# Number of filler matmuls the Tensor engine issues in the routing phase, before the count/rank matmuls and before the slot matmuls

A Trainium2 kernel in raw Bass, reviewed for correctness before it was run.

## The reference

~~~python
import numpy as np
import jax
import jax.numpy as jnp
def _softmax(x, axis=-1):
    return jax.nn.softmax(x, axis=axis)
def _gelu(x):
    return jax.nn.gelu(x, approximate=True)
def _silu(x):
    return jax.nn.silu(x)
def _sigmoid(x):
    return jax.nn.sigmoid(x)
def _layernorm(x, axis=-1, eps=1e-05):
    m = jnp.mean(x, axis=axis, keepdims=True)
    v = jnp.var(x, axis=axis, keepdims=True)
    return (x - m) / jnp.sqrt(v + eps)
def _scatter_add(tgt, idx, src, axis=0):
    return tgt.at[idx].add(src)
def _segment_sum(src, seg, n):
    return jax.ops.segment_sum(src, seg, n)
kernel_name = 'mk_flamingo_gated_d1_seqx_r8_90b618'
def setup_inputs(seed: int=0):
    np.random.seed(seed)
    _w = jnp.asarray
    def _rec_inputs():
        import jax
        import jax.numpy as jnp
        _rk = jax.random.key(seed)
        x = 0.0003765 + 1 * jax.random.normal(jax.random.fold_in(_rk, 1), (8, 128, 256), jnp.float32)
        _lenS = 128 - jax.random.randint(jax.random.fold_in(_rk, 7), (8,), 0, max(1, 128 // 4) + 1, jnp.int32)
        _lenS2 = 128 - jax.random.randint(jax.random.fold_in(_rk, 8), (8,), 0, max(1, 128 // 4) + 1, jnp.int32)
        _ctx_2048P = jax.random.normal(jax.random.fold_in(_rk, 11), (8, 16, 256), jnp.float32)
        _ctx_2048c = jax.random.dirichlet(jax.random.fold_in(_rk, 511), 0.3 * jnp.ones((16,), jnp.float32), (8, 128))
        _ctx_2048t = jnp.einsum('bsk,bkd->bsd', _ctx_2048c, _ctx_2048P)
        _ctx_2048t = _ctx_2048t * jax.lax.rsqrt(jnp.mean(jnp.square(_ctx_2048t)) + 1e-12) * 0.953939
        ctx_2048 = -0.000292821 + 1.00034 * (_ctx_2048t + 0.3 * jax.random.normal(jax.random.fold_in(_rk, 611), (8, 128, 256), jnp.float32))
        _g = jax.random.normal(jax.random.fold_in(_rk, 9001), (2, 1), jnp.float32)
        _g = jnp.sign(_g) * jnp.maximum(jnp.abs(_g), 1.0) + (_g == 0) * 1.0
        g_xattn = _g[0]
        g_ffn = _g[1]
        return (x, ctx_2048, g_xattn, g_ffn)
    x, ctx_2048, g_xattn, g_ffn = _rec_inputs()
    def _L0_xattn_setup():
        import jax, jax.numpy as jnp
        import numpy as np
        key = jax.random.key(seed)
        k1, k2, k3, k4, k5 = jax.random.split(key, 5)
        B, D_MODEL, L = (2, 128, 256)
        HEAD_DIM = 8
        H = D_MODEL // HEAD_DIM
        return {'k': jax.random.normal(k1, (B, D_MODEL, L), dtype=jnp.float32), 'v': jax.random.normal(k2, (B, D_MODEL, L), dtype=jnp.float32), 'q': jax.random.normal(k3, (B, D_MODEL, L), dtype=jnp.float32), 'ssm_kernel': jax.random.normal(k4, (H, L), dtype=jnp.float32), 'D': jax.random.normal(k5, (H,), dtype=jnp.float32), 'head_dim': HEAD_DIM}
    _L0_xattn_all = _L0_xattn_setup()
    _L0_xattn_in = {k: v for k, v in _L0_xattn_all.items() if k in ('ssm_kernel', 'D')}
    del _L0_xattn_all
    def _L0_ffn_setup():
        import jax, jax.numpy as jnp
        import numpy as np
        H, I, E = (256, 512, 8)
        B, S = (2, 256)
        key = jax.random.key(seed)
        ks = jax.random.split(key, 5)
        scale = 0.02
        return {'hidden_states': jax.random.normal(ks[0], (B, S, H), dtype=jnp.float32), 'router_w': jax.random.normal(ks[1], (H, E), dtype=jnp.float32) * scale, 'gate_w': jax.random.normal(ks[2], (E, H, I), dtype=jnp.float32) * scale, 'up_w': jax.random.normal(ks[3], (E, H, I), dtype=jnp.float32) * scale, 'down_w': jax.random.normal(ks[4], (E, I, H), dtype=jnp.float32) * scale}
    _L0_ffn_all = _L0_ffn_setup()
    _L0_ffn_in = {k: v for k, v in _L0_ffn_all.items() if k in ('router_w', 'gate_w', 'up_w', 'down_w')}
    del _L0_ffn_all
    return {'x': x, 'ctx_2048': ctx_2048, 'g_xattn': g_xattn, 'g_ffn': g_ffn, 'L0_xattn_ssm_kernel': _L0_xattn_in['ssm_kernel'], 'L0_xattn_D': _L0_xattn_in['D'], 'L0_ffn_router_w': _L0_ffn_in['router_w'], 'L0_ffn_gate_w': _L0_ffn_in['gate_w'], 'L0_ffn_up_w': _L0_ffn_in['up_w'], 'L0_ffn_down_w': _L0_ffn_in['down_w']}
def reference(x, ctx_2048, g_xattn, g_ffn, L0_xattn_ssm_kernel, L0_xattn_D, L0_ffn_router_w, L0_ffn_gate_w, L0_ffn_up_w, L0_ffn_down_w):
    import jax
    import jax.numpy as jnp
    def _L0_xattn_ref(k, v, q, ssm_kernel, D, head_dim):
        import jax, jax.numpy as jnp
        import numpy as np
        B, HD, L = k.shape
        H = HD // head_dim
        fft_size = 2 * L
        k_ = k.reshape(B, H, head_dim, L)
        v_ = v.reshape(B, H, head_dim, L)
        q_ = q.reshape(B, H, head_dim, L)
        kv = jnp.einsum('bhil,bhjl->bijhl', k_, v_)
        kv_f = jnp.fft.rfft(kv, n=fft_size)
        kernel_f = jnp.fft.rfft(ssm_kernel, n=fft_size)
        y = jnp.fft.irfft(kv_f * kernel_f, n=fft_size)[..., :L]
        out = y + kv * D[None, None, None, :, None]
        out = jnp.einsum('bijhl,bhil->bjhl', out, q_)
        out = jnp.transpose(out, (0, 2, 1, 3)).reshape(B, H * head_dim, L)
        return out.astype(k.dtype)
    def _L0_ffn_ref(hidden_states, router_w, gate_w, up_w, down_w):
        import jax, jax.numpy as jnp
        import numpy as np
        H, I, E = (256, 512, 8)
        B, S = (2, 256)
        hidden_shape = hidden_states.shape
        x = hidden_states.reshape(-1, hidden_shape[-1])
        route = jax.nn.sigmoid(x @ router_w)
        max_ind = jnp.argmax(route, axis=1)
        max_prob = jnp.take_along_axis(route, max_ind[:, None], axis=1)
        out = jnp.zeros_like(x)
        num_experts = gate_w.shape[0]
        for e in range(num_experts):
            mask = (max_ind == e)[:, None]
            h = jax.nn.silu(x @ gate_w[e]) * (x @ up_w[e])
            out = out + jnp.where(mask, h @ down_w[e], 0.0)
        out = out * max_prob
        return out.reshape(hidden_shape)
    x = x + jnp.tanh(g_xattn[0]) * _L0_xattn_ref(ctx_2048, ctx_2048, _layernorm(x, axis=-1), L0_xattn_ssm_kernel, L0_xattn_D, 8)
    x = x + jnp.tanh(g_ffn[0]) * _L0_ffn_ref(_layernorm(x, axis=-1), L0_ffn_router_w, L0_ffn_gate_w, L0_ffn_up_w, L0_ffn_down_w)
    return x
_drawn_inputs = setup_inputs
def setup_inputs(seed=0):
    import zlib
    import numpy as np
    out = dict(_drawn_inputs(seed))
    spreads = {}
    factors = {'L0_ffn_router_w': 8.0, 'L0_ffn_gate_w': 8.0, 'L0_ffn_up_w': 8.0, 'L0_ffn_down_w': 8.0}
    for name, (base, spread) in spreads.items():
        noise = np.random.default_rng([zlib.crc32(name.encode()), seed]).standard_normal(out[name].shape)
        drawn = base * np.exp(spread * noise) if base else spread * noise
        out[name] = jnp.asarray(drawn.astype(out[name].dtype))
    for name, factor in factors.items():
        out[name] = (out[name] * factor).astype(out[name].dtype)
    return out
~~~

## The kernel before

This version passed the check below.

~~~python
import concourse.bass as bass
from concourse import mybir
from contextlib import ExitStack
def flamingo_gated_block(nc: bass.Bass, x, ctx, g_xattn, g_ffn, conv_kernel, conv_skip,
                         router_w, gate_w, up_w, down_w, out):
    fp32 = mybir.dt.float32
    bf16 = mybir.dt.bfloat16
    f16 = mybir.dt.float16
    i32 = mybir.dt.int32
    ALU = mybir.AluOpType
    ACT = mybir.ActivationFunctionType
    AX = mybir.AxisListType
    P = 128
    B, C, L = x.shape
    H = conv_kernel.shape[0]
    D = C // H
    LB = L // P
    PAIRS = D * D
    NP = PAIRS * B
    E, _, F = gate_w.shape
    KD = L // P
    KF = F // P
    N = B * C
    FULL = N // P
    NBLK = FULL + E - 1
    TURNS = (NBLK - 1) // 2
    SURE = (FULL - 2) // 2
    assert FULL % 2 == 0 and NBLK == 2 * TURNS + 1
    EPS = 1e-5
    TR = 4
    MEAN, RSTD, COEF = L, L + 1, L + 2
    ROW = L + 3
    SKIP = 4 * N
    stack = ExitStack()
    with stack:
        def sb(name, shape, dt=fp32):
            return stack.enter_context(nc.sbuf_tensor(name, shape, dt))
        def sem(name):
            return stack.enter_context(nc.semaphore(name))
        wg = sb("wg", [P, E, KD, F])
        wu = sb("wu", [P, E, KD, F])
        wd = sb("wd", [P, E, KF, L])
        wr = sb("wr", [P, KD, E])
        xcs = sb("xcs", [P, max(2 * B * L, NBLK * ROW)])
        xs = xcs[:, 0:B * L].rearrange("p (b l) -> p b l", b=B)
        cs = xcs[:, B * L:2 * B * L].rearrange("p (b l) -> p b l", b=B)
        xb = xcs[:, 0:NBLK * ROW].rearrange("p (s r) -> p s r", r=ROW)
        kT = sb("kT", [P, H, LB, D, B])
        qT = sb("qT", [P, H, LB, D, B])
        x2T = kT[:, :, :, :, :].rearrange("p h a d b -> p (h a d b)").rearrange("p (b k c) -> p b k c", b=B, k=KD)
        toep = sb("toep", [P, H, L])
        ring = sb("ring", [P, (TR + 2) * LB * NP])
        kv = ring[:, 0:TR * LB * NP].rearrange("p (t a i j b) -> p t a i j b", t=TR, a=LB, i=D, j=D)
        prod = ring[:, TR * LB * NP:].rearrange("p (t a i j b) -> p t a i j b", t=2, a=LB, i=D, j=D)
        att = sb("att", [P, LB, H, D, B])
        qn = att[:, :, :, :, :].rearrange("p a h j b -> p (a h j b)").rearrange("p (b l) -> p b l", b=B)
        xrow = sb("xrow", [P, B, ROW])
        kpad = sb("kpad", [H, P + L])
        conv_k = sb("conv_k", [H, L])
        skip = sb("skip", [H, 1])
        ident = sb("ident", [P, P])
        tri = sb("tri", [P, P], bf16)
        ones = sb("ones", [P, P], bf16)
        ones_f = sb("ones_f", [P, P])
        wrc = sb("wrc", [P, KD, E])
        gates = sb("gates", [P, 2])
        spare = sb("spare", [P, 1])
        tanhs = sb("tanhs", [P, 2])
        stats = sb("stats", [P, 2, B, 6])
        mv = sb("mv", [P, 2, B, 2])
        std = sb("std", [P, 2, B])
        rstd = sb("rstd", [P, 2, B])
        shift = sb("shift", [P, B])
        k_thr = sb("k_thr", [P, NBLK + 1])
        e_score = sb("e_score", [P, E])
        row_num = sb("row_num", [P, P])
        token = sb("token", [P, B])
        turn_row = sb("turn_row", [P, 2, TURNS])
        tri_e = sb("tri_e", [P, E, E])
        z = sb("z", [P, B, E])
        enz = sb("enz", [P, B, E])
        low = sb("low", [P, B])
        top = sb("top", [P, B])
        cand = sb("cand", [P, B, E])
        topc = sb("topc", [P, B])
        oh = sb("oh", [P, B, E], bf16)
        cmpb = sb("cmpb", [P, E, FULL])
        nblk = sb("nblk", [P, E])
        startm = sb("startm", [P, E, E])
        startb = sb("startb", [P, E])
        place = sb("place", [P, B, E])
        row_of = sb("row_of", [P, B])
        over = sb("over", [P, B, NBLK + 1])
        row_in = sb("row_in", [P, B])
        blk_of = sb("blk_of", [P, B])
        at_row = sb("at_row", [P, B, P], f16)
        at_blk = sb("at_blk", [P, B, 2, NBLK], f16)
        miss = sb("miss", [P, NBLK])
        fetch = sb("fetch", [P, NBLK], i32)
        store = sb("store", [P, NBLK], i32)
        cmpp = sb("cmpp", [P, 2, TURNS])
        n_row = sb("n_row", [P, 1])
        n_more = sb("n_more", [P, 2], i32)
        cmps = sb("cmps", [P, NBLK, E])
        blk_expert = sb("blk_expert", [P, NBLK], i32)
        cut = [0]
        def ff(n):
            cut[0] += 2 * n
            return ring[:, cut[0] - 2 * n:cut[0]].rearrange("p (t n) -> p t n", t=2)
        xn, xT, sg, hid, hT, yo = ff(L), ff(L), ff(F), ff(F), ff(F), ff(L)
        banks = stack.enter_context(nc.psum_tensor("banks", [P, 8, 512], fp32))
        bank = [banks[:, i, :] for i in range(8)]
        kpad_dram = nc.dram_tensor("kpad_dram", [H, P + L], fp32).ap()
        rows_dram = nc.dram_tensor("rows_dram", [N, ROW], fp32).ap()
        ctx_in = [sem(f"ctx_in{i}") for i in range(2)]; x_in = [sem(f"x_in{i}") for i in range(2)]; conv_in = sem("conv_in"); gates_in = sem("gates_in")
        wr_in = sem("wr_in"); wts_in = sem("wts_in")
        kpad_zero = sem("kpad_zero"); kpad_full = sem("kpad_full"); kpad_out = sem("kpad_out")
        toep_in = [sem(f"toep_in{i}") for i in range(H // TR)]
        ident_made = sem("ident_made"); ident_zero = sem("ident_zero"); consts_made = sem("consts_made")
        consts_step = sem("consts_step")
        colsum_done = sem("colsum_done"); wrc_made = sem("wrc_made")
        tanh_made = sem("tanh_made")
        ln_step = sem("ln_step"); std_made = sem("std_made"); q_made = sem("q_made"); q_made_act = sem("q_made_act"); shift_made = sem("shift_made")
        k_turned = sem("k_turned"); kT_made = sem("kT_made")
        q_turned = sem("q_turned"); qT_made = sem("qT_made")
        kv_made = [sem(f"kv_made{i}") for i in range(TR)]
        conv_done = [sem(f"conv_done{i}") for i in range(TR)]
        conv_read = [sem(f"conv_read{i}") for i in range(2)]
        prod_made = sem("prod_made")
        att_made = sem("att_made")
        att_turned = sem("att_turned"); x2_made = sem("x2_made"); x2_turned = sem("x2_turned"); x2T_made = sem("x2T_made"); logits_done = sem("logits_done")
        z_made = sem("z_made"); enz_made = sem("enz_made"); route_step = sem("route_step"); top_made = sem("top_made"); onehot_made = sem("onehot_made")
        counts_done = sem("counts_done"); ranks_done = sem("ranks_done"); spots_made = sem("spots_made"); slots_done = sem("slots_done")
        slots_made = sem("slots_made"); experts_made = sem("experts_made")
        rows_made = sem("rows_made"); rows_out = sem("rows_out")
        xb_in = [sem(f"xb_in{i}") for i in range(2)]
        xn_made = sem("xn_made"); xn_turned = sem("xn_turned"); xT_made = sem("xT_made")
        gate_done = sem("gate_done"); up_done = sem("up_done"); silu_made = sem("silu_made")
        hid_made = sem("hid_made"); hid_turned = sem("hid_turned"); hT_made = sem("hT_made")
        down_done = sem("down_done"); y_made = sem("y_made")
        y_out = [sem(f"y_out{i}") for i in range(2)]
        def backwards(ap):
            *outer, (step, n) = ap.ap
            return bass.AP(ap.tensor, ap.offset + step * (n - 1), [*outer, (-step, n)])
        def in_time_blocks(ap, turned=False):
            ap = ap.rearrange("p (a l) -> p a l", a=LB)
            return backwards(ap) if turned else ap
        half = B // 2
        Q_DVE = 5
        CONSTS = 7
        block = stack.enter_context(nc.Block())
        def steps(eng, one, finish):
            one(1, 1)
            one(2, 0)
            with eng.Fori(1, SURE) as t:
                one(t * 2 + 1, 1)
                one(t * 2 + 2, 0)
            evens = eng.value_load(n_more[0:1, 0:1], min_val=SURE, max_val=TURNS)
            odds = eng.value_load(n_more[0:1, 1:2], min_val=SURE, max_val=TURNS - 1)
            with eng.Fori(SURE, TURNS - 1) as t:
                with eng.If(evens > t):
                    one(t * 2 + 1, 1)
                with eng.If(odds > t):
                    one(t * 2 + 2, 0)
            with eng.If(evens > TURNS - 1):
                one(2 * TURNS - 1, 1)
            with eng.If(evens > odds):
                finish(odds * 2 + 2, 0)
            with eng.If(odds > evens - 1):
                finish(odds * 2 + 1, 1)
        @block.sync
        def _(sp):
            sp.dma_start(conv_k[:, :], conv_kernel).then_inc(conv_in, 16)
            sp.dma_start(skip[:, :], conv_skip.rearrange("(h o) -> h o", o=1)).then_inc(conv_in, 16)
            for i in range(2):
                sp.dma_start(cs[:, i * half:(i + 1) * half],
                             ctx.rearrange("b c l -> c b l")[:, i * half:(i + 1) * half]).then_inc(ctx_in[i], 16)
            sp.wait_ge(kpad_full, 2)
            sp.wait_ge(kpad_zero, 1)
            sp.dma_start(kpad_dram, kpad[:, :]).then_inc(kpad_out, 16)
            for i in range(2):
                sp.dma_start(xs[:, i * half:(i + 1) * half], x.rearrange("b c l -> c b l")[:, i * half:(i + 1) * half]
                             ).then_inc(x_in[i], 16)
            sp.wait_ge(kpad_out, 16)
            for t in range(H // TR):
                sp.dma_start(toep[:, t * TR:(t + 1) * TR, :],
                             bass.AP(kpad_dram.tensor, t * TR * (P + L), [[1, P], [P + L, TR], [1, L]])
                             ).then_inc(toep_in[t], 16)
            with sp.Fori(0, E) as e:
                def of(w):
                    return w[:, bass.ds(e, 1)].rearrange("p o k n -> p (o k) n")
                def row(w, k):
                    return w[bass.ds(e, 1)].rearrange("o (p k) n -> p (o k) n", k=k)
                sp.dma_start(of(wg), row(gate_w, KD)).then_inc(wts_in, 16)
                sp.dma_start(of(wu), row(up_w, KD)).then_inc(wts_in, 16)
                sp.dma_start(of(wd), row(down_w, KF)).then_inc(wts_in, 16)
            sp.wait_ge(rows_made, 1)
            sp.dma_start(rows_dram.rearrange("(b c) r -> c b r", b=B), xrow[:, :, :]).then_inc(rows_out, 16)
        @block.gpsimd
        def _(pool):
            nc.gpsimd.memset(kpad[:, L:L + P], 0.0).then_inc(kpad_zero, 1)
            nc.gpsimd.memset(ident[:, :], 0.0).then_inc(ident_zero, 1)
            pool.wait_ge(ident_zero, 1)
            nc.gpsimd.affine_select(out=ident[:, :], in_=ident[:, :], compare_op=ALU.not_equal, fill=1.0, base=0,
                                    pattern=[[-1, P]], channel_multiplier=1).then_inc(ident_made, 1)
            nc.gpsimd.memset(ones_f[:, :], 1.0).then_inc(consts_step, 1)
            nc.gpsimd.memset(tri[:, :], 1.0).then_inc(consts_step, 1)
            nc.gpsimd.memset(ones[:, :], 1.0).then_inc(consts_step, 1)
            nc.gpsimd.memset(tri_e[:, :, :], float(P)).then_inc(consts_step, 1)
            pool.wait_ge(consts_step, 4)
            nc.gpsimd.affine_select(out=tri[:, :], in_=tri[:, :], compare_op=ALU.is_gt, fill=0.0, base=0,
                                    pattern=[[1, P]], channel_multiplier=-1).then_inc(consts_made, 1)
            nc.gpsimd.affine_select(out=tri_e[:, :, :], in_=tri_e[:, :, :], compare_op=ALU.is_gt, fill=0.0, base=0,
                                    pattern=[[1, E], [-1, E]], channel_multiplier=0).then_inc(consts_made, 1)
            def count(dst, pattern, base=0, per_partition=0):
                nc.gpsimd.iota(dst, pattern=pattern, base=base, channel_multiplier=per_partition,
                               allow_small_or_imprecise_dtypes=True).then_inc(consts_made, 1)
            count(k_thr[:, :], [[P, NBLK + 1]])
            count(e_score[:, :], [[-1, E]], base=E)
            count(row_num[:, :], [[1, P]])
            count(token[:, :], [[C, B]], per_partition=1)
            count(turn_row[:, :, :], [[P, 2], [2 * P, TURNS]], base=2 * P)
            pool.wait_ge(kT_made, 4)
            with pool.Fori(0, H // TR) as t:
                for u in range(TR):
                    h = t * TR + u
                    pool.wait_ge(conv_done[u], t + 1)
                    for a in range(LB):
                        k = kT[:, bass.ds(h, 1), a, :, :].rearrange("p o d b -> p (o d) b")
                        nc.gpsimd.tensor_tensor(kv[:, u, a], k.unsqueeze(2).to_broadcast([P, D, D, B]),
                                                k.unsqueeze(1).to_broadcast([P, D, D, B]),
                                                ALU.mult).then_inc(kv_made[u], 1)
            def gather(s):
                if s >= 2:
                    pool.wait_ge(xb_in[s % 2], 16 * (s // 2))
                pool.indirect_dma_start(out=xb[:, s, :], out_offset=None, in_=rows_dram,
                                        in_offset=bass.IndirectOffsetOnAxis(ap=fetch[:, s:s + 1], axis=0)
                                        ).then_inc(xb_in[s % 2], 16)
            last_token = nc.gpsimd.to_reg(N - 1)
            def send(s):
                pool.wait_ge(y_made, s + 1)
                pool.indirect_dma_start(out=out, out_offset=bass.IndirectOffsetOnAxis(ap=store[:, s:s + 1], axis=0),
                                        in_=yo[:, s % 2, :], in_offset=None, bounds_check=last_token,
                                        oob_is_err=False).then_inc(y_out[s % 2], 16)
            pool.wait_ge(slots_made, 1)
            pool.wait_ge(rows_out, 16)
            for s in range(4):
                gather(s)
            pool.wait_ge(slots_made, 3)
            pool.wait_ge(experts_made, 1)
            more = [pool.value_load(n_more[0:1, 0:1], min_val=SURE, max_val=TURNS),
                    pool.value_load(n_more[0:1, 1:2], min_val=SURE, max_val=TURNS - 1)]
            def if_there(one, s):
                if s < FULL:
                    one(s)
                elif s < NBLK:
                    with pool.If(more[s % 2] > s // 2 - 1):
                        one(s)
            for s in range(NBLK):
                if_there(gather, s + 4)
                if_there(send, s)
            pool.wait_ge(y_out[0], more[0] * 16 + 16)
            pool.wait_ge(y_out[1], more[1] * 16 + 16)
        @block.scalar
        def _(act):
            act.dma_start(wr[:, :, :], router_w.rearrange("(p k) e -> p k e", k=KD)).then_inc(wr_in, 16)
            act.dma_start(gates[:, 0:1], g_xattn.partition_broadcast(P)).then_inc(gates_in, 16)
            act.dma_start(gates[:, 1:2], g_ffn.partition_broadcast(P)).then_inc(gates_in, 16)
            def copy_turned(src, dst, turned, made):
                for i, n in enumerate((0, 2, 1, 3)):
                    a, b0 = n // 2, (n % 2) * half
                    act.wait_ge(turned, i + 1)
                    nc.scalar.activation(dst[:, :, a, :, b0:b0 + half].rearrange("p h d b -> p b h d"),
                                         bank[src + n][:, :].rearrange("p (b h d) -> p b h d", b=half, d=D),
                                         ACT.Copy).then_inc(made, 1)
            def root(n):
                act.wait_ge(ln_step, n + 1)
                nc.scalar.activation(std[:, n, :], std[:, n, :], ACT.Sqrt).then_inc(std_made, 1)
            copy_turned(0, kT, k_turned, kT_made)
            root(0)
            act.wait_ge(shift_made, 1)
            for b in range(Q_DVE, B):
                nc.scalar.activation(in_time_blocks(qn[:, b, :], True), in_time_blocks(xs[:, b, :]), ACT.Identity,
                                     scale=rstd[:, 0, b:b + 1], bias=shift[:, b:b + 1]).then_inc(q_made_act, 1)
            copy_turned(4, qT, q_turned, qT_made)
            act.wait_ge(gates_in, 32)
            nc.scalar.activation(tanhs[:, :], gates[:, :], ACT.Tanh).then_inc(tanh_made, 1)
            nc.scalar.activation(spare[:, :], std[:, 0, 0:1], ACT.Sqrt)
            for n in range(4):
                act.wait_ge(x2_turned, n + 1)
                nc.scalar.activation(x2T[:, 2 * n:2 * n + 2].rearrange("p b k c -> p (b k c)"), bank[n][:, :],
                                     ACT.Copy).then_inc(x2T_made, 1)
            root(1)
            act.wait_ge(z_made, 1)
            nc.scalar.activation(enz[:, :, :], z[:, :, :], ACT.Exp, scale=-1.0).then_inc(enz_made, 1)
            def copy_xT(s, par):
                act.wait_ge(xn_turned, s + 1)
                nc.scalar.activation(xT[:, par, :], bank[4][:, par * L:par * L + L], ACT.Copy).then_inc(xT_made, 1)
            def silu(s, par):
                act.wait_ge(gate_done, s + 1)
                nc.scalar.activation(sg[:, par, :], bank[par][:, :], ACT.Silu).then_inc(silu_made, 1)
            def copy_hT(s, par):
                act.wait_ge(hid_turned, s + 1)
                nc.scalar.activation(hT[:, par, :], bank[5 + par][:, :], ACT.Copy).then_inc(hT_made, 1)
            def one(s, par):
                copy_hT(s - 1, 1 - par)
                silu(s, par)
                copy_xT(s + 1, 1 - par)
            def finish(s, par):
                copy_hT(s - 1, 1 - par)
                silu(s, par)
                copy_hT(s, par)
            copy_xT(0, 0)
            silu(0, 0)
            copy_xT(1, 1)
            act.wait_ge(experts_made, 1)
            steps(act, one, finish)
        @block.vector
        def _(dve):
            for par in range(2):
                dve.sem_inc(conv_read[par], 1)
            dve.wait_ge(conv_in, 32)
            nc.vector.tensor_copy(kpad[:, 0:L - 1], backwards(conv_k[:, 1:L])).then_inc(kpad_full, 1)
            nc.vector.tensor_tensor(kpad[:, L - 1:L], conv_k[:, 0:1], skip[:, :], ALU.add).then_inc(kpad_full, 1)
            own = [0]
            def link(ins):
                own[0] += 1
                ins.then_inc(route_step, 1)
                dve.wait_ge(route_step, own[0])
            def statistics(n, rows):
                for b in range(B):
                    if n == 0 and b % half == 0:
                        dve.wait_ge(x_in[b // half], 16)
                    ins = nc.vector.bn_stats(stats[:, n, b, :], rows[:, b, 0:L])
                link(ins)
                for b in range(B):
                    ins = nc.vector.bn_aggr(mv[:, n, b, :], stats[:, n, b, :])
                link(ins)
                nc.vector.tensor_scalar(std[:, n, :], mv[:, n, :, 1], EPS, None, ALU.add).then_inc(ln_step, 1)
                dve.wait_ge(std_made, n + 1)
                link(nc.vector.reciprocal(rstd[:, n, :], std[:, n, :]))
            statistics(0, xs)
            nc.vector.scalar_tensor_tensor(out=shift[:, :], in0=mv[:, 0, :, 0], scalar=-1.0, in1=rstd[:, 0, :],
                                           op0=ALU.mult, op1=ALU.mult).then_inc(shift_made, 1)
            for b in range(Q_DVE):
                nc.vector.tensor_scalar(in_time_blocks(qn[:, b, :], True), in_time_blocks(xs[:, b, :]),
                                        mv[:, 0, b, 0:1], rstd[:, 0, b:b + 1],
                                        ALU.subtract, ALU.mult).then_inc(q_made, 1)
            dve.wait_ge(colsum_done, 1)
            for k in range(KD):
                nc.vector.scalar_tensor_tensor(out=wrc[:, k, :], in0=bank[3][:, 0:E], scalar=-1.0 / L,
                                               in1=wr[:, k, :], op0=ALU.mult, op1=ALU.add).then_inc(wrc_made, 1)
            dve.wait_ge(qT_made, 4)
            with dve.Fori(0, H // TR) as t:
                for u in range(TR):
                    h = t * TR + u
                    par = u % 2
                    dve.wait_ge(conv_done[u], t + 2)
                    q = qT[:, bass.ds(h, 1), :, :, :].rearrange("p o a d b -> p (o a d) b")
                    y = banks[:, 2 * par:2 * par + 2, :].rearrange("p a (i j b) -> p (a i) j b", i=D, j=D)
                    nc.vector.tensor_tensor(prod[:, par].rearrange("p a i j b -> p (a i) j b"), y,
                                            q.unsqueeze(2).to_broadcast([P, LB * D, D, B]),
                                            ALU.mult).then_inc(conv_read[par], 1)
                    dve.wait_ge(conv_read[par], t * (TR // 2) + u // 2 + 2)
                    o = att[:, :, bass.ds(h, 1), :, :].rearrange("p a o j b -> p (a o) (j b)")
                    nc.vector.tensor_reduce(o, prod[:, par].rearrange("p a i j b -> p a (j b) i"), AX.X,
                                            ALU.add).then_inc(att_made, 1)
            dve.wait_ge(tanh_made, 1)
            for n in range(4):
                dve.wait_ge(att_turned, n + 1)
                nc.vector.scalar_tensor_tensor(
                    out=xrow[:, 2 * n:2 * n + 2, 0:L].rearrange("p b (a l) -> p b a l", a=LB),
                    in0=backwards(bank[4 + n % 3][:, :].rearrange("p (b a l) -> p b a l", b=2, a=LB)),
                    scalar=tanhs[:, 0:1], in1=xs[:, 2 * n:2 * n + 2, :].rearrange("p b (a l) -> p b a l", a=LB),
                    op0=ALU.mult, op1=ALU.add).then_inc(x2_made, 1)
            dve.wait_ge(x2_made, 4)
            statistics(1, xrow)
            nc.vector.tensor_copy(xrow[:, :, MEAN], mv[:, 1, :, 0])
            nc.vector.tensor_copy(xrow[:, :, RSTD], rstd[:, 1, :])
            def over_e(ap):
                return ap.unsqueeze(2).to_broadcast([P, B, E])
            def per_b(ap):
                return ap.unsqueeze(1).to_broadcast([P, B, E])
            dve.wait_ge(logits_done, 4)
            nc.vector.tensor_tensor(z[:, :, :], bank[7][:, 0:B * E].rearrange("p (b e) -> p b e", b=B),
                                    over_e(rstd[:, 1, :]), ALU.mult).then_inc(z_made, 1)
            dve.wait_ge(enz_made, 1)
            dve.wait_ge(consts_made, CONSTS)
            link(nc.vector.tensor_scalar(enz[:, :, :], enz[:, :, :], 1.0, None, ALU.add))
            link(nc.vector.tensor_reduce(low[:, :], enz[:, :, :], AX.X, ALU.min))
            link(nc.vector.tensor_tensor(cand[:, :, :], enz[:, :, :], over_e(low[:, :]), ALU.is_equal))
            nc.vector.reciprocal(top[:, :], low[:, :]).then_inc(top_made, 1)
            link(nc.vector.tensor_tensor(cand[:, :, :], cand[:, :, :], per_b(e_score[:, :]), ALU.mult))
            link(nc.vector.tensor_reduce(topc[:, :], cand[:, :, :], AX.X, ALU.max))
            nc.vector.tensor_tensor(oh[:, :, :], cand[:, :, :], over_e(topc[:, :]),
                                    ALU.is_equal).then_inc(onehot_made, 1)
            dve.wait_ge(top_made, 1)
            nc.vector.tensor_scalar(xrow[:, :, COEF], top[:, :], tanhs[:, 1:2], None, ALU.mult).then_inc(rows_made, 1)
            dve.wait_ge(ranks_done, 1)
            link(nc.vector.tensor_tensor(cmpb[:, :, :], bank[6][:, 0:E].unsqueeze(2).to_broadcast([P, E, FULL]),
                                         k_thr[:, 0:FULL].unsqueeze(1).to_broadcast([P, E, FULL]), ALU.is_gt))
            link(nc.vector.tensor_reduce(nblk[:, :], cmpb[:, :, :], AX.X, ALU.add))
            link(nc.vector.tensor_tensor(startm[:, :, :], nblk[:, :].unsqueeze(1).to_broadcast([P, E, E]),
                                         tri_e[:, :, :], ALU.mult))
            link(nc.vector.tensor_reduce(startb[:, :], startm[:, :, :], AX.X, ALU.add))
            link(nc.vector.tensor_tensor(place[:, :, :], bank[5][:, 0:B * E].rearrange("p (b e) -> p b e", b=B),
                                         per_b(startb[:, :]), ALU.add))
            link(nc.vector.tensor_tensor(place[:, :, :], place[:, :, :], oh[:, :, :], ALU.mult))
            link(nc.vector.tensor_reduce(row_of[:, :], place[:, :, :], AX.X, ALU.add))
            link(nc.vector.tensor_tensor(over[:, :, :], row_of[:, :].unsqueeze(2).to_broadcast([P, B, NBLK + 1]),
                                         k_thr[:, :].unsqueeze(1).to_broadcast([P, B, NBLK + 1]), ALU.is_ge))
            link(nc.vector.tensor_reduce(blk_of[:, :], over[:, :, 1:NBLK], AX.X, ALU.add))
            link(nc.vector.scalar_tensor_tensor(out=row_in[:, :], in0=blk_of[:, :], scalar=-float(P), in1=row_of[:, :],
                                                op0=ALU.mult, op1=ALU.add))
            nc.vector.tensor_tensor(at_blk[:, :, 1, :], over[:, :, 0:NBLK], over[:, :, 1:NBLK + 1],
                                    ALU.subtract).then_inc(spots_made, 1)
            nc.vector.tensor_tensor(at_row[:, :, :], row_in[:, :].unsqueeze(2).to_broadcast([P, B, P]),
                                    row_num[:, :].unsqueeze(1).to_broadcast([P, B, P]),
                                    ALU.is_equal).then_inc(spots_made, 1)
            dve.wait_ge(spots_made, 1)
            nc.vector.tensor_tensor(at_blk[:, :, 0, :], at_blk[:, :, 1, :],
                                    token[:, :].unsqueeze(2).to_broadcast([P, B, NBLK]),
                                    ALU.mult).then_inc(spots_made, 1)
            link(nc.vector.scalar_tensor_tensor(out=n_row[:, :], in0=nblk[:, E - 1:E], scalar=float(P),
                                                in1=startb[:, E - 1:E], op0=ALU.mult, op1=ALU.add))
            nc.vector.tensor_tensor(cmpp[:, :, :], n_row[:, :].unsqueeze(2).to_broadcast([P, 2, TURNS]),
                                    turn_row[:, :, :], ALU.is_gt)
            link(nc.vector.tensor_tensor(cmps[:, :, 1:E], startb[:, 1:E].unsqueeze(1).to_broadcast([P, NBLK, E - 1]),
                                         k_thr[:, 0:NBLK].unsqueeze(2).to_broadcast([P, NBLK, E - 1]), ALU.is_le))
            dve.wait_ge(slots_done, 1)
            nc.vector.tensor_copy(fetch[:, :], bank[7][:, 0:NBLK]).then_inc(slots_made, 1)
            nc.vector.tensor_scalar(miss[:, :], bank[7][:, NBLK:2 * NBLK], -float(SKIP), float(SKIP),
                                    ALU.mult, ALU.add).then_inc(slots_made, 1)
            with nc.allow_low_precision(reason="whole numbers below 2 ** 24"):
                nc.vector.tensor_reduce(n_more[:, :], cmpp[:, :, :], AX.X, ALU.add)
                nc.vector.tensor_reduce(blk_expert[:, :], cmps[:, :, 1:E], AX.X, ALU.add).then_inc(experts_made, 1)
            dve.wait_ge(slots_made, 2)
            nc.vector.tensor_tensor(store[:, :], miss[:, :], bank[7][:, 0:NBLK], ALU.add).then_inc(slots_made, 1)
            def xb_at(s):
                return xb[:, s, :] if isinstance(s, int) else xb[:, bass.ds(s, 1), :].rearrange("p o r -> p (o r)")
            def normalise(s, par, arrived):
                dve.wait_ge(xb_in[par], arrived)
                nc.vector.tensor_scalar(xn[:, par, :], xb_at(s)[:, 0:L], xb_at(s)[:, MEAN:MEAN + 1],
                                        xb_at(s)[:, RSTD:RSTD + 1], ALU.subtract, ALU.mult).then_inc(xn_made, 1)
            def gated(s, par):
                dve.wait_ge(silu_made, s + 1)
                dve.wait_ge(up_done, s + 1)
                nc.vector.tensor_tensor(hid[:, par, :], sg[:, par, :], bank[2 + par][:, :],
                                        ALU.mult).then_inc(hid_made, 1)
            def combine(s, par, sent):
                dve.wait_ge(down_done, s + 1)
                if sent is not None:
                    dve.wait_ge(y_out[par], sent)
                nc.vector.scalar_tensor_tensor(out=yo[:, par, :], in0=bank[7][:, par * L:par * L + L],
                                               scalar=xb_at(s)[:, COEF:COEF + 1], in1=xb_at(s)[:, 0:L],
                                               op0=ALU.mult, op1=ALU.add).then_inc(y_made, 1)
            def one(s, par):
                normalise(s + 1, 1 - par, (s + par) * 8 + 16)
                gated(s, par)
                combine(s - 1, 1 - par, None if isinstance(s, int) and s < 3 else (s - 1 - (1 - par)) * 8)
            def finish(s, par):
                gated(s, par)
                combine(s - 1, 1 - par, (s - 1 - (1 - par)) * 8)
                combine(s, par, (s - par) * 8)
            normalise(0, 0, 16)
            normalise(1, 1, 16)
            gated(0, 0)
            dve.wait_ge(experts_made, 1)
            steps(dve, one, finish)
        @block.tensor
        def _(pe):
            def keep_busy(n, data):
                for _ in range(n):
                    nc.tensor.matmul(bank[0][:, :], ident[:, :], data.rearrange("p a l -> p (a l)"),
                                     start=True, stop=True)
            for u in range(TR):
                pe.sem_inc(conv_done[u], 1)
            pe.wait_ge(ident_made, 1)
            for n in (0, 2, 1, 3):
                a, b0 = n // 2, (n % 2) * half
                pe.wait_ge(ctx_in[n % 2], 16)
                for b in range(half):
                    mm = nc.tensor.transpose(bank[n][:, b * C:b * C + C], cs[:, b0 + b, a * P:a * P + P], ident[:, :])
                mm.then_inc(k_turned, 1)
            pe.wait_ge(kT_made, 4)
            pe.wait_ge(wr_in, 16)
            pe.wait_ge(consts_step, 4)
            for k in range(KD):
                mm = nc.tensor.matmul(bank[3][:, 0:E], ones_f[:, :], wr[:, k, :], start=(k == 0), stop=(k == KD - 1))
            mm.then_inc(colsum_done, 1)
            def convolve(h):
                t, u, par = h // TR, h % TR, h % 2
                pe.wait_ge(toep_in[t], 16)
                pe.wait_ge(kv_made[u], (t + 1) * LB)
                pe.wait_ge(conv_read[par], h // 2 + 1)
                if h == 1:
                    pe.wait_ge(wrc_made, KD)
                cols = [kv[:, u, a].rearrange("p i j b -> p (i j b)") for a in range(LB)]
                nc.tensor.matmul(bank[2 * par][:, :], toep[:, h, P:L], cols[0], start=True, stop=True)
                nc.tensor.matmul(bank[2 * par + 1][:, :], toep[:, h, 0:P], cols[0], start=True, stop=False)
                nc.tensor.matmul(bank[2 * par + 1][:, :], toep[:, h, P:L], cols[1], start=False,
                                 stop=True).then_inc(conv_done[u], 1)
            keep_busy(3, cs[:, 0:2])
            convolve(0)
            for n in (0, 2, 1, 3):
                a, b0 = n // 2, (n % 2) * half
                pe.wait_ge(q_made, min(b0 + half, Q_DVE))
                if b0 + half > Q_DVE:
                    pe.wait_ge(q_made_act, b0 + half - Q_DVE)
                for b in range(half):
                    mm = nc.tensor.transpose(bank[4 + n][:, b * C:b * C + C], qn[:, b0 + b, a * P:a * P + P],
                                             ident[:, :])
                mm.then_inc(q_turned, 1)
            for h in range(1, H):
                convolve(h)
            pe.wait_ge(att_made, H)
            for n in range(4):
                if n == 3:
                    pe.wait_ge(x2_made, 1)
                for b in range(2):
                    for a in range(LB):
                        mm = nc.tensor.transpose(bank[4 + n % 3][:, (b * LB + a) * P:(b * LB + a) * P + P],
                                                 att[:, a, :, :, 2 * n + b].rearrange("p h j -> p (h j)"),
                                                 ident[:, :])
                mm.then_inc(att_turned, 1)
            def turn_x2(n):
                pe.wait_ge(x2_made, n + 1)
                for b in range(2):
                    for k in range(KD):
                        mm = nc.tensor.transpose(bank[n][:, (b * KD + k) * P:(b * KD + k) * P + P],
                                                 xrow[:, 2 * n + b, k:L:KD], ident[:, :])
                mm.then_inc(x2_turned, 1)
            def logits(n):
                pe.wait_ge(x2T_made, n + 1)
                for b in (2 * n, 2 * n + 1):
                    for k in range(KD):
                        mm = nc.tensor.matmul(bank[7][:, b * E:b * E + E], x2T[:, b, k, :], wrc[:, k, :],
                                              start=(k == 0), stop=(k == KD - 1))
                mm.then_inc(logits_done, 1)
            turn_x2(0)
            for n in range(1, 4):
                turn_x2(n)
                logits(n - 1)
            logits(3)
            keep_busy(3, toep[:, 0:2])
            pe.wait_ge(onehot_made, 1)
            pe.wait_ge(consts_made, CONSTS)
            nc.tensor.matmul(bank[5][:, 0:B * E], tri[:, :], oh[:, :, :].rearrange("p b e -> p (b e)"),
                             start=True, stop=False)
            for k in range(1, B):
                nc.tensor.matmul(bank[5][:, k * E:B * E], ones[:, :],
                                 oh[:, 0:B - k, :].rearrange("p b e -> p (b e)"), start=False, stop=(k == B - 1))
            for b in range(B):
                mm = nc.tensor.matmul(bank[6][:, 0:E], ones[:, :], oh[:, b, :], start=(b == 0), stop=(b == B - 1))
            mm.then_inc(ranks_done, 1)
            keep_busy(4, toep[:, 0:2])
            pe.wait_ge(spots_made, 3)
            for b in range(B):
                mm = nc.tensor.matmul(bank[7][:, 0:2 * NBLK], at_row[:, b, :],
                                      at_blk[:, b, :, :].rearrange("p a s -> p (a s)"),
                                      start=(b == 0), stop=(b == B - 1))
            mm.then_inc(slots_done, 1)
            keep_busy(4, toep[:, 0:2])
            def turn_x(s, par):
                pe.wait_ge(xn_made, s + 1)
                for k in range(KD):
                    mm = nc.tensor.transpose(bank[4][:, par * L + k * P:par * L + k * P + P], xn[:, par, k::KD],
                                             ident[:, :])
                mm.then_inc(xn_turned, 1)
            def expert(s):
                at = blk_expert[0:1, s:s + 1] if isinstance(s, int) else blk_expert[0:1, bass.ds(s, 1)]
                return nc.tensor.value_load(at, min_val=0, max_val=E - 1)
            def gate_up(s, par):
                e = expert(s)
                pe.wait_ge(xT_made, s + 1)
                for w, base, done in ((wg, 0, gate_done), (wu, 2, up_done)):
                    for k in range(KD):
                        mm = nc.tensor.matmul(bank[base + par][:, :], xT[:, par, k * P:k * P + P],
                                              w[:, bass.ds(e, 1), k, :].rearrange("p o f -> p (o f)"),
                                              start=(k == 0), stop=(k == KD - 1))
                    mm.then_inc(done, 1)
            def turn_h(s, par):
                pe.wait_ge(hid_made, s + 1)
                for k in range(KF):
                    mm = nc.tensor.transpose(bank[5 + par][:, k * P:k * P + P], hid[:, par, k::KF], ident[:, :])
                mm.then_inc(hid_turned, 1)
            def down(s, par):
                e = expert(s)
                pe.wait_ge(hT_made, s + 1)
                pe.wait_ge(y_made, s)
                for k in range(KF):
                    mm = nc.tensor.matmul(bank[7][:, par * L:par * L + L], hT[:, par, k * P:k * P + P],
                                          wd[:, bass.ds(e, 1), k, :].rearrange("p o f -> p (o f)"),
                                          start=(k == 0), stop=(k == KF - 1))
                mm.then_inc(down_done, 1)
            def one(s, par):
                turn_h(s - 1, 1 - par)
                gate_up(s, par)
                turn_x(s + 1, 1 - par)
                down(s - 1, 1 - par)
            def finish(s, par):
                turn_h(s - 1, 1 - par)
                gate_up(s, par)
                down(s - 1, 1 - par)
                turn_h(s, par)
                down(s, par)
            pe.wait_ge(experts_made, 1)
            turn_x(0, 0)
            pe.wait_ge(wts_in, 16 * 3 * E)
            gate_up(0, 0)
            turn_x(1, 1)
            steps(pe, one, finish)
_INS = ['x', 'ctx_2048', 'g_xattn', 'g_ffn', 'L0_xattn_ssm_kernel', 'L0_xattn_D', 'L0_ffn_router_w',
        'L0_ffn_gate_w', 'L0_ffn_up_w', 'L0_ffn_down_w']
def kernel(**inputs):
    import numpy as _np
    import concourse.bacc as _bacc
    from concourse import mybir as _mybir
    from concourse.bass_utils import run_bass_kernel_spmd as _run
    nc = _bacc.Bacc("TRN2", target_bir_lowering=False, num_devices=1)
    arrays, args = {}, []
    for name in _INS:
        a = _np.ascontiguousarray(inputs[name])
        arrays[f"in_{name}_dram"] = a
        args.append(nc.dram_tensor(f"in_{name}_dram", a.shape, _mybir.dt.from_np(a.dtype), kind="ExternalInput").ap())
    b, c, l = inputs['x'].shape
    args.append(nc.dram_tensor("out_dram", (b * c, l), _mybir.dt.float32, kind="ExternalOutput").ap())
    flamingo_gated_block(nc, *args)
    r = _run(nc, [arrays], core_ids=[0])
    return r.results[0]["out_dram"].reshape(b, c, l)
~~~

## The change

The kernel fills Tensor-engine waits with throw-away matmuls of the identity against `toep[:, 0:2]` into `bank[0]`, so that the array keeps its warm clock until the expert phase. This version shortens two of those fillers, from three to one before the expert counts and from four to three before the token slots are placed. The Tensor engine then reaches `onehot_made` and `spots_made` sooner and does not hold up the routing chain. The arithmetic of the block is unchanged.

~~~diff
--- before.py
+++ after.py
@@ -541,9 +541,9 @@
             for n in range(1, 4):
                 turn_x2(n)
                 logits(n - 1)
             logits(3)
-            keep_busy(3, toep[:, 0:2])
+            keep_busy(1, toep[:, 0:2])
             pe.wait_ge(onehot_made, 1)
             pe.wait_ge(consts_made, CONSTS)
             nc.tensor.matmul(bank[5][:, 0:B * E], tri[:, :], oh[:, :, :].rearrange("p b e -> p (b e)"),
                              start=True, stop=False)
@@ -552,9 +552,9 @@
                                  oh[:, 0:B - k, :].rearrange("p b e -> p (b e)"), start=False, stop=(k == B - 1))
             for b in range(B):
                 mm = nc.tensor.matmul(bank[6][:, 0:E], ones[:, :], oh[:, b, :], start=(b == 0), stop=(b == B - 1))
             mm.then_inc(ranks_done, 1)
-            keep_busy(4, toep[:, 0:2])
+            keep_busy(3, toep[:, 0:2])
             pe.wait_ge(spots_made, 3)
             for b in range(B):
                 mm = nc.tensor.matmul(bank[7][:, 0:2 * NBLK], at_row[:, b, :],
                                       at_blk[:, b, :, :].rearrange("p a s -> p (a s)"),
~~~

## The check

The check is the build for the chip, then a run in the instruction-level simulator with its race detector on. The run must end, and the outputs must be finite and agree with the reference within bounds. The ways it can end:

A. it passes
B. a data race: two accesses to the same memory (SBUF, PSUM or DRAM) that nothing orders, a PSUM bank conflict among them
C. a semaphore race: a wait that different increments can meet, or an increment or clear that is not ordered with a wait and can change what the wait sees
D. deadlock or hang: instructions wait on each other for ever, whether the build finds the cycle, the simulator stops, or the run times out
E. NaN or inf turns up in an output or on the way
F. wrong values: finite, but they differ from the reference by more than the check allows
G. a read of memory that was never written or still holds another tile's data, or an access out of bounds
H. the build refuses the kernel: no space, an operand or instruction that the hardware rules do not allow, or a check of the builder such as low-precision accumulation
I. the chip stops the program with an error

## The review, before the run

The diff removes three matmuls from the Tensor queue. None of them carries a `then_inc`, so no semaphore total changes. What remains is whether anything depended on their writes, their reads or the time they took.

**Filler target, `bank[0]`.**
- The last reader before the fillers is ScalarE's x2T copy of `bank[n]` with n = 0.
- `logits(3)` executes `pe.wait_ge(x2T_made, 4)` before the first filler, so all four copies out of banks 0 to 3 have finished.
- The next user is `gate_up(0, 0)`, on the same engine, with `start=(k == 0)` over all 512 columns. ScalarE reads the bank only after `gate_done`.
- No filler value is read, and no accumulation relies on filler-set written bits. Safe with any filler count.

**Filler source.** `toep[:, 0:2]` is loaded under `toep_in[0]`, which `convolve(0)` waited for. `toep` is not aliased and is not written again. The shape is still 2 × 256 = 512 columns, one bank.

**Counts and ranks, now reached two matmuls earlier.**
- `oh` is covered by `pe.wait_ge(onehot_made, 1)`. `tri` is covered by `consts_made` at 7 (two selects and five iotas). `ones` is covered by `consts_step` at 4, waited for earlier and also transitively.
- Banks 5 and 6 were last read by VectorE's x2 step for n = 1 and n = 2. `turn_x2(3)` waited for `x2_made` ≥ 4.
- In bank 5 the first matmul has `start=True` over all 64 columns, and the later ones accumulate into suffixes. Bank 6 is its own group. Both are unchanged.

**Slots, now reached one more matmul earlier.**
- `spots_made` receives exactly three increments, all from VectorE: `at_blk` half 1, `at_row`, `at_blk` half 0. PE waits for 3.
- Bank 7 held the logits. VectorE read them for `z` before `z_made`, and `enz`, `oh`, `ranks_done` and `spots_made` all follow that read. The overwrite is ordered.
- While VectorE reads banks 5 and 6 after `ranks_done`, the fillers write bank 0 only, so no bank is shared.

**Expert phase, possibly entered sooner.**
- Weights: `pe.wait_ge(wts_in, 16 * 3 * E)` is 384, and the loop issues 24 DMAs of 16.
- `turn_x` waits for `xn_made`. Its bank 4 was drained by `x2_made` ≥ 4, and the second half is written after `xT_made` ≥ 1 through `gate_up(0, 0)`.
- `turn_h` reuses banks 5 and 6 after `hid_made`, which VectorE raises long after reading counts and ranks.
- `down` reuses bank 7 after `hT_made` and `y_made` ≥ s. The `fetch`, `miss` and `store` reads precede `gated` on VectorE.
- `blk_expert` is behind `experts_made`.

**Aliased SBUF.** Gathers into `xb` overwrite `xs` and `cs`. They start after `rows_out`, which follows `rows_made` and the last x2 read. The only filler that reads `cs` is the early one, which is unchanged and ordered before the convolutions. The `ring` buffers taken over by `xn`, `xT` and the rest were last read in the convolution phase, behind `att_made`.

**Deadlock.** Removing instructions with no wait and no increment adds no edge to the wait graph. The `steps` loops, the `y_out` thresholds and the final pool waits are untouched.

**Build and numerics.** No operand, shape or dtype changes. A colder array clock would alter time only, which the Trainium skill's TensorE page describes as clock gating.

**Least trusted place.** The earlier arrival at `onehot_made` and `spots_made` deserves the least trust. Every reuse of banks 0, 4, 5, 6 and 7 is closed by a wait quoted above, so no hazard was found there. The remaining risk is a race elsewhere.

Chances: A 96%, B 1.5%, C 0.5%, D 0.5%, E 0.3%, F 0.5%, G 0.3%, H 0.2%, I 0.2%.

Forecast: A

## The result

The version passed the check.

## An earlier try

An earlier version of this change failed with a data race:

~~~text
PsumBankConflict: PSUM bank conflict (core 0): DVE READ(banks) and the earlier PE WRITE(banks) both use PSUM bank 0, partitions 0-31, and nothing orders them: the earlier instruction is PE instruction #88 and engine DVE is only synchronized with PE instructions through #82. Two engines may not access one 2048-byte PSUM bank within the same 32-partition quadrant at the same time, reads included and whether or not their bytes overlap (here partitions 0-127 on PE and 0-127 on DVE): the bank is one single-ported RAM per partition and the hardware does not arbitrate. On trn2 the NEFF runs to completion and NRT reports TRAINIUM_NC_ERROR_TYPE_PSUM_COLLISION (NRT_EXEC_COMPLETED_WITH_ERR, code 1004), a colliding read can return corrupted data and a colliding Activation or DVE write is mostly dropped; measured for every pairing of a PE write, an Activation read or write and a DVE read or write in one block, clean across quadrants and across banks. Order the two with a semaphore wait, or put them on different banks. (neuron-cc's scheduler fences such pairs, in a pass concourse does not run; Tile serializes the accesses to each PSUM bank.)
[cut]
~~~

From that version to this one:

~~~diff
--- before.py
+++ after.py
@@ -513,7 +513,6 @@
                 mm.then_inc(q_turned, 1)
             for h in range(1, H):
                 convolve(h)
-            keep_busy(3, cs[:, 0:2])
             pe.wait_ge(att_made, H)
             for n in range(4):
                 if n == 3:
@@ -554,7 +553,7 @@
             for b in range(B):
                 mm = nc.tensor.matmul(bank[6][:, 0:E], ones[:, :], oh[:, b, :], start=(b == 0), stop=(b == B - 1))
             mm.then_inc(ranks_done, 1)
-            keep_busy(4, toep[:, 0:2])
+            keep_busy(3, toep[:, 0:2])
             pe.wait_ge(spots_made, 3)
             for b in range(B):
                 mm = nc.tensor.matmul(bank[7][:, 0:2 * NBLK], at_row[:, b, :],
~~~

## Which parts matter

Each of these was run through the same check:

- the change without its part at lines 545 to 545 (from `keep_busy(3, toep[:, 0:2])`) of the kernel before: passed the check
- the change without its part at lines 556 to 556 (from `keep_busy(4, toep[:, 0:2])`) of the kernel before: passed the check

## Why

The change only lowers the count in two `keep_busy` calls. Their matmuls carry no `then_inc` and no wait, so no semaphore total moves. It holds because each filler's place in the Tensor queue already orders `bank[0]` against other engines, whatever the count.

**First filler, now `keep_busy(1, toep[:, 0:2])`.** Before it, `turn_x2(0)` filled `bank[0]` and ScalarE copied it into `x2T`. `logits(3)` runs `pe.wait_ge(x2T_made, n + 1)` with n = 3. That is all four copies, so the read of `bank[0]` is over.

**Second filler, now `keep_busy(3, toep[:, 0:2])`.** While it runs, VectorE can read the counts in bank 6 and then the ranks in bank 5. The filler writes bank 0 only. After the unchanged third toep filler, the next writer of bank 0 is `gate_up(0, 0)` on the same engine, with `start=(k == 0)` over all 512 columns. ScalarE reads it after `gate_done`.

**Matmuls reached earlier.** The rank group waits for `onehot_made`, and the slot group for `pe.wait_ge(spots_made, 3)`, which exactly three VectorE instructions raise. Neither relied on filler time.

**The slip that broke it.** The earlier try had a further `keep_busy(3, cs[:, 0:2])` after the last `convolve` and before `pe.wait_ge(att_made, H)`. With B = 8, H = 16 and D = 8, the PE instructions up to there, matmuls and transposes alone, are:
- 16 for k, 2 for the column sum, 3 early fillers and 3 for `convolve(0)`, which makes 24;
- 16 for q, which makes 40;
- 45 for `convolve(1)` to `convolve(15)`, which makes 85.

The added fillers are 86 to 88. The report names PE instruction #88, which is the last of them. It says DVE is synchronized through #82, the last matmul of `convolve(14)`, whose `conv_done` DVE waits for.

So the reader is VectorE's product for h = 14. That head has `par` 0 and reads banks 0 and 1. `convolve(15)` has `par` 1 and, of the two `conv_read` semaphores, waits only for `conv_read[1]`, so PE could reach the fillers with that read still open. One line lower they would have followed all 16 `att_made` increments. Each increment comes after the product has read its banks, through `dve.wait_ge(conv_read[par], t * (TR // 2) + u // 2 + 2)`. That placement was not run.

**What the runs decide.** The counts (3, 4), (1, 4), (3, 3) and (1, 3) at the two changed toep fillers all passed. The (1, 4) version is the earlier try minus the `cs` filler, so that filler alone accounts for the race.

The filler that stays before `convolve(0)` is safe, because PE has passed `pe.wait_ge(kT_made, 4)`: ScalarE has then copied banks 0 to 3 out.

**Not settled.** No timing is shown, so nothing says that the shorter fillers gain time or keep the array warm. Whether the filler could also have spoiled values for h = 14 is not shown either, since that run stopped at the conflict.

## On a chip

The pass says nothing about speed: the Trainium skill's page on TensorE says that idle gaps past about 3.4 µs return the array to half clock, and whether one and three fillers bridge the waits is not run. That bank 0 cannot collide around the two changed toep fillers rests on the waits in the code, which do not depend on timing.

## The review in hindsight

The forecast of A was right. The deciding step was that `logits(3)` "executes `pe.wait_ge(x2T_made, 4)` before the first filler, so all four copies out of banks 0 to 3 have finished", joined with "the next user is `gate_up(0, 0)`, on the same engine". Together these close `bank[0]` on both sides and give "Safe with any filler count", with which the four passing combinations of counts agree.

The review also noted that the second filler and VectorE's reads of banks 5 and 6 share no bank. That is the same question the earlier try failed on, asked of `bank[0]` at another place.

It named earlier arrival at `onehot_made` and `spots_made` as the least trusted place and closed it with the waits. No real flaw shows.

## What to carry to other kernels

A throw-away matmul is still a PSUM write: before adding or moving one, find the last access to its bank by another engine and the wait on PE, ahead of the filler, that covers it, and check that no value or open accumulation group in that bank is still needed and that the next access by another engine is ordered after the filler. Fillers into the same bank passed after `x2T_made` and collided one line ahead of `att_made`. When only the count of such a filler changes, check that it carries no increment and that the instructions after it have waits of their own. In a double-buffered loop, the last trip's wait may cover one half only, and only that half's earlier use, so either half may still be in use just after the loop.
